# A change to a kernel

A Trainium2 kernel in Tile for eight cores. Each change is traced through the code before it is run; then its result is given, and at the end why.

## The inputs

From the reference program:

~~~python
kernel_name = 'mk_adj_preln_d2_adj_256_b15b07'
~~~

The reference program's inputs, by name, type and shape, before any split over the cores:

~~~text
x: bfloat16 [64, 256, 256]
adj: bfloat16 [64, 256, 256]
L0_gnn_w_se: bfloat16 [3, 256]
L0_gnn_b_se: bfloat16 [3]
L0_gnn_conv1_w: bfloat16 [256, 256, 1]
L0_gnn_bn1_g: bfloat16 [256]
L0_gnn_bn1_b: bfloat16 [256]
L0_gnn_bn1_m: bfloat16 [256]
L0_gnn_bn1_v: bfloat16 [256]
L0_gnn_conv2_w: bfloat16 [256, 256, 17]
L0_gnn_bn2_g: bfloat16 [256]
L0_gnn_bn2_b: bfloat16 [256]
L0_gnn_bn2_m: bfloat16 [256]
L0_gnn_bn2_v: bfloat16 [256]
L0_gnn_w_msg: bfloat16 [256, 256]
L0_gnn_b_msg: bfloat16 [256]
L0_gnn_w_ih: bfloat16 [768, 512]
L0_gnn_b_ih: bfloat16 [768]
L0_gnn_w_hh: bfloat16 [768, 256]
L0_gnn_b_hh: bfloat16 [768]
L1_gnn_weight: bfloat16 [512, 256]
L1_gnn_bias: bfloat16 [256]
~~~

## The kernel

This version passes the check below.

~~~python
import contextlib
from concourse import mybir, bass
from concourse.libnrt import PhysicalAddress, get_dma_mask_from_physical, logical_to_physical_core_id
AF = mybir.ActivationFunctionType
ALU = mybir.AluOpType
BF = mybir.dt.bfloat16
F32 = mybir.dt.float32
EPS = 1e-5
ARMS = 512
GROUPS = [list(range(8))]
O_W2, O_SL, O_GS, O_US, O_X, O_D, O_E, O_UG, O_XC = 0, 4352, 6912, 8448, 15616, 24320, 35200, 44992, 102336
def input_shard_spec():
    sh = ("core_a", "core_b", "hbm")
    return {"x": (sh, None, None), "adj": (sh, None, None), "L0_gnn_conv2_w": ("core_a", "hbm", None),
            "L0_gnn_w_ih": ("core_a", ("core_b", "hbm")), "L0_gnn_w_hh": ("core_a", "core_b")}
def send_to_rank0(tc, cc, sem, dst, src):
    for arm in tc.SwitchCoreId([mybir.EngineType.Pool], n=ARMS):
        rank = arm.logical % 8
        to = logical_to_physical_core_id(arm.logical - rank, arm.node_id_4)
        pa = PhysicalAddress.from_phys(to, node_id=arm.node_id_4)
        cc.remote_dma(dst[:, rank], src, remote_sem=sem, pid=pa.pnc, routing_id=pa.rid,
                      dma_engine_mask=get_dma_mask_from_physical(arm.pa.phys, to))
        if rank == 0:
            peers = [logical_to_physical_core_id(arm.logical + r, arm.node_id_4) for r in range(8)]
            total = sum(bin(get_dma_mask_from_physical(p, to)).count("1") for p in peers)
            cc.wait_inc(sem, total, acquire=[dst])
class Stream:
    def __init__(self, gen, t0, t1, work, after=(), lag=0.0):
        self.gen, self.t0, self.t1, self.work = gen, t0, t1, work
        self.after, self.lag = after, lag
        self.spent = self.ready = 0.0
        self.end = None
    def due(self):
        return self.t0 + (self.t1 - self.t0) * self.spent / self.work
    def start(self):
        if any(a.end is None for a in self.after):
            return None
        return max([self.ready] + [a.end + self.lag for a in self.after])
def schedule(streams):
    now = 0.0
    live = list(streams)
    while live:
        starts = [(st.start(), st) for st in live]
        starts = [(t, st) for t, st in starts if t is not None]
        now = max(now, min(t for t, _ in starts))
        st = min((x for t, x in starts if t <= now), key=lambda x: x.due())
        try:
            cost, delay = next(st.gen)
            now += cost
            st.spent += cost
            st.ready = now + delay
        except StopIteration:
            st.end = max(st.ready, 0.0)
            live.remove(st)
def chain(*gs):
    for g in gs:
        yield from g
def drain(g):
    for _ in g:
        pass
def kernel(tc, ins, outs):
    nc = tc.nc
    x, adj, out = ins["x"], ins["adj"], outs[0]
    NS = 8
    NP = NS // 2
    U = 34
    L = 8 * U
    sub, add, mult = ALU.subtract, ALU.add, ALU.mult
    PE = mybir.EngineType.PE
    with contextlib.ExitStack() as stack:
        cst = stack.enter_context(tc.sbuf_pool(name="cst", bufs=1))
        wk = stack.enter_context(tc.sbuf_pool(name="wk", bufs=2))
        ps = stack.enter_context(tc.psum_pool(name="ps", bufs=1))
        ov = stack.enter_context(tc.sbuf_pool(name="ov", bufs=1))
        def mmt(name="mm"):
            return ps.tile([128, 512], F32, name=name, tag="mm", bufs=6)
        def tpt(name="tp"):
            return ps.tile([128, 1024], BF, name=name, tag="tp", bufs=2)
        idn = cst.tile([128, 128], BF, name="idn")
        mhalf = cst.tile([128, 4], F32, name="mhalf")
        x_sb = cst.tile([128, 16, 256], BF, name="x_sb")
        xr = x[:, :, :].rearrange("b (t p) d -> p (b t) d", p=128)
        ar = adj[:, :, :].rearrange("b (t p) d -> p (b t) d", p=128)
        w2 = ov.tile([128, 128, 17], BF, name="w2", offset=O_W2)
        vec = cst.tile([128, 32], BF, name="vec")
        vrow = {}
        for nm in ("bn1_v", "bn2_v", "bn1_g", "bn2_g", "bn1_m", "bn2_m", "bn1_b", "bn2_b", "b_ih", "b_hh"):
            vrow[nm] = 2 * len(vrow) if nm != "b_hh" else 22
        row = 28
        def vload(eng, nm):
            src = ins["L0_gnn_" + nm]
            n = src.shape[0] // 128
            eng.dma_start(out=vec[:, vrow[nm]:vrow[nm] + n], in_=src[:].rearrange("(r p) -> p r", p=128))
        w1 = ov.tile([128, 2, 256], BF, name="w1", offset=O_D)
        wse = ov.tile([128, 256], BF, name="wse", offset=O_E + 8704)
        bse = cst.tile([128, 3], BF, name="bse")
        wm = ov.tile([128, 2, 256], BF, name="wm", offset=O_E + 7680)
        adj_sb = ov.tile([128, NP, 4, 256], BF, name="adj_sb", offset=O_XC)
        bmb = cst.tile([128, 256], BF, name="bmb")
        brow = cst.tile([128, 256], BF, name="brow")
        wg = ov.tile([128, 2, 3, 128], BF, name="wg", offset=O_D + 8704)
        wl1 = cst.tile([128, 4, 256], BF, name="wl1")
        SLR = [ov.tile([128, 1280], BF, name="SLR%d" % h, offset=(O_SL, O_XC + 4096)[h]) for h in range(2)]
        SL = [t[:, 0:1024].rearrange("p (s t m) -> p s t m", s=4, t=2) for t in SLR]
        SR = [t[:, 1024:1280].rearrange("p (t s c) -> p t s c", t=2, s=4) for t in SLR]
        def xload(eng, a, b):
            eng.dma_start(out=x_sb[:, a:b, :], in_=xr[:, a:b, :])
        xload(nc.sync, 0, 4)
        vload(nc.scalar, "bn2_v")
        vload(nc.sync, "bn1_v")
        vload(nc.scalar, "bn2_g")
        xload(nc.sync, 4, 8)
        nc.scalar.dma_start(out=w1[:], in_=ins["L0_gnn_conv1_w"][:, :, :].rearrange("(t p) i k -> p t (i k)", p=128))
        nc.sync.dma_start(out=w2[:], in_=ins["L0_gnn_conv2_w"][:, :, :])
        vload(nc.scalar, "bn1_g")
        for j, nm in enumerate(("w_ih", "w_hh")):
            nc.sync.dma_start(out=wg[:, j], in_=ins["L0_gnn_" + nm][:, :].rearrange("(t p) i -> p t i", p=128))
        nc.scalar.dma_start(out=wm[:], in_=ins["L0_gnn_w_msg"][:, :].rearrange("(t p) i -> p t i", p=128))
        xload(nc.sync, 8, 16)
        nc.gpsimd.memset(idn[:], 0.0)
        nc.gpsimd.affine_select(out=idn[:], in_=idn[:], compare_op=ALU.not_equal, fill=1.0, base=0,
                                pattern=[[-1, 128]], channel_multiplier=1)
        nc.gpsimd.memset(mhalf[:], -0.5)
        nc.gpsimd.memset(wse[:], 0.0)
        nc.vector.memset(brow[:], 0.0)
        vload(nc.scalar, "b_ih")
        vload(nc.scalar, "b_hh")
        nc.scalar.dma_start(out=wse[0:3, :], in_=ins["L0_gnn_w_se"][:, :])
        for nm in ("bn1_m", "bn1_b", "bn2_m", "bn2_b"):
            vload(nc.gpsimd, nm)
        nc.scalar.dma_start(out=bse[:], in_=ins["L0_gnn_b_se"][:].unsqueeze(0).to_broadcast([128, 3]))
        nc.sync.dma_start(out=bmb[:], in_=ins["L0_gnn_b_msg"][:].unsqueeze(0).to_broadcast([128, 256]))
        nc.sync.dma_start(out=brow[0:1, :], in_=ins["L1_gnn_bias"][:].unsqueeze(0))
        nc.vector.memset(SLR[0][:], 0.0)
        def late_loads():
            nc.vector.memset(wl1[:, 0, 0:2], 0.0)
            yield
            nc.sync.dma_start(out=wl1[:], in_=ins["L1_gnn_weight"][:, :].rearrange("(t p) i -> p t i", p=128))
        X = [ov.tile([128, 2, 4, L], BF, name="X%d" % h, offset=O_X + 4352 * h) for h in range(2)]
        D = ov.tile([128, 2, 10, L], BF, name="D", offset=O_D)
        E = ov.tile([128, 2, 9, L], BF, name="E", offset=O_E)
        e0 = cst.tile([128, 128], BF, name="e0")
        def diag(h):
            v = SLR[h][:, 0:1152].rearrange("p (s x) -> p s x", x=288)
            return v[:, :, 0:256].rearrange("p s (t m) -> p s t m", t=2)
        def ones(h):
            nc.gpsimd.memset(diag(h)[:, :, :, 9:11], 1.0)
            nc.gpsimd.memset(SR[h][:, :, :, 11:13], 1.0)
        def fills():
            for h in range(2):
                xv = X[h][:].rearrange("p e q (r u) -> p (e q r) u", u=U)
                nc.gpsimd.memset(xv[:, :, 0:1], 0.0)
                nc.gpsimd.memset(xv[:, :, U - 1:U], 0.0)
                if h == 0:
                    ones(0)
                yield
            nc.gpsimd.memset(e0[:], 0.0)
            nc.gpsimd.memset(e0[0:1, :], 1.0)
            yield
        P1 = tc.manual_schedule(engines={PE, mybir.EngineType.SP, mybir.EngineType.DVE, mybir.EngineType.Pool, mybir.EngineType.Activation})
        P1.__enter__()
        bnv = cst.tile([128, 4], F32, name="bnv")
        sc = cst.tile([128, 4], F32, name="sc")
        bi = cst.tile([128, 4], F32, name="bi")
        sco = cst.tile([128, 1], F32, name="sco")
        vT = cst.tile([128, 32], F32, name="vT")
        brz = cst.tile([128, 4], F32, name="brz")
        bih, bhh = vrow["b_ih"], vrow["b_hh"]
        pid = nc.vector.partition_id()
        spid = nc.sync.snap(nc.sync.partition_id())
        g8 = nc.vector.snap((pid % 4 // 2) * 8)
        ot = nc.vector.snap(pid // 4)
        def vectors():
            nc.vector.tensor_scalar(bnv[:], vec[:, 0:4], EPS, None, op0=add)
            nc.gpsimd.tensor_tensor(bnv[:], bnv[:], mhalf[:], op=ALU.pow)
            yield
            nc.vector.tensor_tensor(sc[:], bnv[:], vec[:, 4:8], op=mult)
            nc.vector.tensor_copy(sco[:], sc[:, bass.ds(ot + 2, 1)])
            yield
            nc.vector.tensor_tensor(bi[:], sc[:], vec[:, 8:12], op=mult)
            nc.vector.tensor_tensor(bi[:], vec[:, 12:16], bi[:], op=sub)
            yield
            nc.vector.tensor_copy(vT[:, bih:28], vec[:, bih:28])
            nc.vector.tensor_tensor(brz[:], vec[:, bih:bih + 4], vec[:, bhh:bhh + 4], op=add)
            yield
        US = ov.tile([128, 28, 128], BF, name="US", offset=O_US)
        CUT = (0, 3, 6, 9, 19, 28)
        UG = [ov.tile([128, 8, 128 * (b - a)], BF, name="UG%d" % q, offset=O_UG + 2048 * a) for q, (a, b) in enumerate(zip(CUT, CUT[1:]))]
        SLOT = (16, 19, 22, 25, 9, 3, 6, 12, 0, 15)
        GS = ov.tile([128, 768], BF, name="GS", offset=O_GS)
        G = cst.tile([128, 8, 768], BF, name="G")
        def wihT(k, c):
            return G[:, 4 * (c // 384) + k, c % 384:c % 384 + 128]
        def whhT(k, c):
            return G[:, 4 * (c // 384) + 2 * k, 384 + c % 384:512 + c % 384]
        def cweights():
            w2c = wk.tile([128, 128, 8], BF, name="w2c", tag="gT")
            w2t = wk.tile([128, 128], BF, name="w2t", tag="pb")
            nc.vector.tensor_scalar(w2c[:], w2[:, :, bass.ds(g8, 8)], sco[:, 0:1], None, op0=mult)
            nc.vector.tensor_scalar(w2t[:], w2[:, :, 16], sco[:, 0:1], None, op0=mult)
            yield
            tp = tpt()
            for k in range(8):
                nc.tensor.transpose(tp[:, k * 128:(k + 1) * 128], w2c[:, :, k], idn[:])
            nc.scalar.activation(US[:, 16:28].rearrange("p (k x) o -> p x k o", x=3)[:, 0:2],
                                 tp[:].rearrange("p (x k o) -> p x k o", x=2, k=4), AF.Copy)
            tp = tpt()
            nc.tensor.transpose(tp[:, 0:128], w2t[:], idn[:])
            yield
            c6 = US[:, 16:28].rearrange("p (a x) o -> p a x o", x=6)
            c3 = US[:, 0:15].rearrange("p (a x) o -> p a x o", x=3)
            ctx = tc.collective(replica_groups=GROUPS, shared_outs=[u[:] for u in UG] + [G[:]], sems=6, alternate_barrier_sems=True)
            cc = ctx.__enter__()
            def send(q):
                a, b = CUT[q], CUT[q + 1]
                cc.remote_dma_broadcast_einops(UG[q][:], US[:, a:b].rearrange("p k o -> p (k o)"),
                                               remote_sem=cc.sems[q], repeat="R p f -> S p R f")
            nc.vector.tensor_tensor(c3[:, 1:3, 0:2], US[:, 16:22].rearrange("p (a x) o -> p a x o", x=3)[:, :, 0:2],
                                    US[:, 22:28].rearrange("p (a x) o -> p a x o", x=3)[:, :, 0:2], op=add)
            nc.vector.tensor_tensor(US[:, 0:2], US[:, 3:5], US[:, 6:8], op=add)
            nc.vector.tensor_tensor(c3[:, 0:3, 2], c3[:, 0:3, 0], c3[:, 0:3, 1], op=add)
            send(0)
            hold = ov.tile([128, 8], BF, name="hold", offset=O_XC)
            nc.vector.tensor_copy(hold[:], US[:, 2, 0:8])
            for p in range(0, NP, 2):
                nc.sync.dma_start(out=adj_sb[:, p:p + 2].rearrange("p a t d -> p (a t) d"), in_=ar[:, 4 * p:4 * p + 8, :])
            yield
            send(1)
            send(2)
            nc.vector.tensor_copy(US[:, 15], tp[:, 0:128])
            nc.vector.tensor_tensor(c3[:, 3:5, 0:2], c6[:, :, 0:2], c6[:, :, 3:5], op=add)
            nc.vector.tensor_tensor(c3[:, 3:5, 2], c3[:, 3:5, 0], c3[:, 3:5, 1], op=add)
            t3 = US[:, 16:28].rearrange("p (a x) o -> p a x o", x=3)
            nc.vector.tensor_tensor(t3[:, :, 2], t3[:, :, 0], t3[:, :, 1], op=add)
            send(3)
            send(4)
            for q in range(5):
                cc.wait_inc(cc.sems[q], 16, acquire=[UG[q][:]])
            yield
            cc.remote_dma_broadcast_einops(G[:], GS[:], remote_sem=cc.sems[5], repeat="R p f -> S p R f")
            cc.wait_inc(cc.sems[5], 16, acquire=[G[:]])
            ctx.__exit__(None, None, None)
            yield
        def wmat(m, x, v, i, o):
            sl = SLOT[m] + x
            q = max(j for j in range(5) if CUT[j] <= sl)
            c = (sl - CUT[q]) * 128
            return UG[q][:, 4 * o + 2 * v + i, c:c + 128]
        def copy(eng, o, i):
            if eng is nc.scalar:
                nc.scalar.activation(o, i, AF.Copy)
            else:
                nc.vector.tensor_copy(o, i)
        def wtrans(dst, src, nk, no, engs):
            for k0 in range(nk):
                tp = tpt()
                for o in range(no):
                    nc.tensor.transpose(tp[:, o * 128:(o + 1) * 128], src[:, o, k0 * 128:(k0 + 1) * 128], idn[:])
                copy(engs[k0 % len(engs)], dst[:, k0, :], tp[:, 0:no * 128])
                yield 0.066 * no, 0.2
        w1T = cst.tile([128, 2, 256], BF, name="w1T")
        wmT = cst.tile([128, 2, 256], BF, name="wmT")
        wsT = cst.tile([128, 2, 4], BF, name="wsT")
        def ln_stats(src, t0, nt):
            g = ln_steps(src, t0, nt)
            next(g)
            return next(g)
        def ln_steps(src, t0, nt):
            st = wk.tile([128, 4, 6], F32, name="st")
            mv = wk.tile([128, 4, 2], F32, name="mv")
            rs = wk.tile([128, 4], F32, name="rs")
            for t in range(nt // 2):
                nc.vector.bn_stats(st[:, t, :], src[:, t0 + t, :])
            yield
            for t in range(nt // 2, nt):
                nc.vector.bn_stats(st[:, t, :], src[:, t0 + t, :])
            for t in range(nt):
                nc.vector.bn_aggr(mv[:, t, :], st[:, t, :])
            nc.vector.tensor_scalar(rs[:, 0:nt], mv[:, 0:nt, 1], EPS, None, op0=add)
            nc.gpsimd.tensor_tensor(rs[:, 0:nt], rs[:, 0:nt], mhalf[:, 0:nt], op=ALU.pow)
            yield mv, rs
        def ln_apply(src, dst, t0, nt, mv, rs, pool_tiles=(), act_tiles=()):
            if pool_tiles or act_tiles:
                nm = wk.tile([128, 4], F32, name="nm")
                nc.vector.scalar_tensor_tensor(nm[:, 0:nt], mv[:, 0:nt, 0], -1.0, rs[:, 0:nt], op0=mult, op1=mult)
            for t in range(nt):
                if t in pool_tiles:
                    nc.gpsimd.tensor_scalar(dst[:, t, :], src[:, t0 + t, :], rs[:, t:t + 1], nm[:, t:t + 1],
                                            op0=mult, op1=add)
                elif t in act_tiles:
                    nc.scalar.activation(dst[:, t, :], src[:, t0 + t, :], AF.Identity, scale=rs[:, t:t + 1], bias=nm[:, t:t + 1])
                else:
                    nc.vector.tensor_scalar(dst[:, t, :], src[:, t0 + t, :], mv[:, t, 0:1], rs[:, t:t + 1], op0=sub, op1=mult)
        hT = [cst.tile([128, 2, 1024], BF, name="hT%d" % h) for h in range(2)]
        def head(p):
            lg = ln_steps(x_sb, 4 * p, 4)
            next(lg)
            if p in (1, 2):
                yield
            mv, rs = next(lg)
            yield
            xn = wk.tile([128, 4, 256], BF, name="xn", tag="f32")
            ln_apply(x_sb, xn, 4 * p, 4, mv, rs, pool_tiles=(3,), act_tiles=(2,))
            yield
            tp = tpt()
            for i in range(2):
                for t in range(4):
                    nc.tensor.transpose(tp[:, i * 512 + t * 128:i * 512 + (t + 1) * 128], xn[:, t, i * 128:(i + 1) * 128], idn[:])
            if p == 1:
                nc.vector.tensor_scalar(hT[p // 2][:, :, (p % 2) * 512:(p % 2 + 1) * 512], tp[:].rearrange("p (i n) -> p i n", i=2), 0.0, None, op0=ALU.max)
            else:
                nc.scalar.activation(hT[p // 2][:, :, (p % 2) * 512:(p % 2 + 1) * 512], tp[:].rearrange("p (i n) -> p i n", i=2), AF.Relu)
            yield 0.5, 1.3
            for o in range(2):
                acc = mmt()
                for k in range(2):
                    nc.tensor.matmul(acc[:], w1T[:, k, o * 128:(o + 1) * 128], hT[p // 2][:, k, (p % 2) * 512:(p % 2 + 1) * 512],
                                     start=(k == 0), stop=(k == 1))
                s0 = 2 * (p % 2)
                nc.scalar.activation(X[p // 2][:].rearrange("p e q (i s u) -> p (e q) i s u", i=2, s=4)[:, :, o, s0:s0 + 2, 1:33],
                                     acc[:].rearrange("p (s u r) -> p r s u", s=2, r=8), AF.Relu,
                                     bias=bi[:, o:o + 1], scale=sc[:, o:o + 1])
            yield 1.05, 1.5
        def xform(h):
            V, G = nc.vector, nc.gpsimd
            xt = X[h]
            def nx(t, a, n):
                f = t[:].rearrange("p e q n -> p (e q n)")[:, a * L + 1:(a + n) * L + 1]
                return f.rearrange("p (a n) -> p a n", a=n)
            def bc(ap, n):
                return ap.unsqueeze(1).to_broadcast([128, n, L])
            def tt(eng, o, a, b):
                eng.tensor_tensor(o, a, b, op=sub)
            def ee(eng, a, b):
                tt(eng, E[:, 0, a - 1:b - 1], D[:, 0, a:b], D[:, 1, a:b])
                n = (b - a) * L - 1
                de, do, eo = (t.rearrange("p a n -> p (a n)") for t in (D[:, 0], D[:, 1], E[:, 1]))
                tt(eng, eo[:, (a - 1) * L:(a - 1) * L + n], de[:, a * L + 1:a * L + 1 + n], do[:, a * L:a * L + n])
            tt(V, E[:, 0, 0], xt[:, 0, 3], xt[:, 1, 3])
            tt(V, E[:, 1, 0:1], nx(xt, 3, 1), xt[:, 1, 3:4])
            tt(G, D[:, :, 4], xt[:, :, 1], xt[:, :, 3])
            tt(V, D[:, :, 2], xt[:, :, 2], xt[:, :, 3])
            ee(V, 2, 3)
            yield
            tt(V, D[:, 0, 3:6:2], xt[:, 1, 0:2], bc(xt[:, 0, 3], 2))
            tt(V, D[:, 1, 3:6:2], nx(xt, 0, 2), bc(xt[:, 1, 3], 2))
            tt(G, D[:, :, 0], xt[:, :, 0], xt[:, :, 1])
            tt(G, D[:, :, 1], xt[:, :, 2], xt[:, :, 1])
            ee(V, 3, 6)
            yield
            tt(V, D[:, :, 6:8], D[:, :, 0:2], D[:, :, 2:4])
            tt(V, D[:, 0, 8:10], D[:, 1, 0:2], D[:, 0, 2:4])
            tt(V, D[:, 1, 8:10], nx(D, 0, 2), D[:, 1, 2:4])
            ee(V, 6, 10)
            yield
        adjT = cst.tile([128, NS, 2, 256], BF, name="adjT")
        xnT = [cst.tile([128, 2, 1024], BF, name="xnT%d" % h) for h in range(2)]
        SLT = cst.tile([128, NS, 2, 128], BF, name="SLT")
        SRT = cst.tile([128, 2, 256], BF, name="SRT")
        def sprep(h):
            if h == 1:
                nc.vector.memset(SLR[1][:], 0.0)
                ones(1)
                yield 0.0, 0.0
            sp = mmt("sp")
            for j in range(8):
                c = j * 128
                for k in range(2):
                    nc.tensor.matmul(sp[:, j * 4:j * 4 + 4], hT[h][:, k, c:c + 128], wsT[:, k, :],
                                     start=(j == 0 and k == 0), stop=(j == 7 and k == 1), skip_group_check=True)
            s32 = wk.tile([128, 8, 3], F32, name="s32")
            nc.vector.tensor_tensor(s32[:], sp[:, 0:32].rearrange("p (j c) -> p j c", c=4)[:, :, 0:3],
                                    bse[:].unsqueeze(1).to_broadcast([128, 8, 3]), op=add)
            hl = wk.tile([128, 8, 8], BF, name="hl")
            sq = wk.tile([128, 8, 3], F32, name="sq")
            nsq = wk.tile([128, 8], F32, name="nsq")
            nc.vector.tensor_copy(hl[:, :, 0:3], s32[:])
            nc.vector.tensor_tensor(hl[:, :, 3:6], s32[:], hl[:, :, 0:3], op=sub)
            nc.vector.tensor_tensor(sq[:], s32[:], s32[:], op=mult)
            nc.vector.tensor_reduce(nsq[:], sq[:], axis=mybir.AxisListType.X, op=add, negate=True)
            nc.vector.tensor_copy(hl[:, :, 6], nsq[:])
            nc.vector.tensor_tensor(hl[:, :, 7], nsq[:], hl[:, :, 6], op=sub)
            hv = hl[:].rearrange("p (s t) c -> p s t c", t=2)
            R = SR[h].rearrange("p t s c -> p s t c")
            Lt = diag(h)
            nc.gpsimd.tensor_copy(R[:, :, :, 0:6], hv[:, :, :, 0:6])
            nc.gpsimd.tensor_copy(R[:, :, :, 6:9], hv[:, :, :, 0:3])
            nc.gpsimd.tensor_copy(R[:, :, :, 9:11], hv[:, :, :, 6:8])
            nc.gpsimd.tensor_scalar(Lt[:, :, :, 0:3], hv[:, :, :, 0:3], 2.0, None, op0=mult)
            nc.gpsimd.tensor_scalar(Lt[:, :, :, 3:9], hv[:, :, :, 0:6], 2.0, None, op0=mult)
            nc.gpsimd.tensor_copy(Lt[:, :, :, 11:13], hv[:, :, :, 6:8])
            yield 0.45, 5.0
            tp = tpt()
            for t in range(2):
                nc.tensor.transpose(tp[:, t * 128:(t + 1) * 128], SR[h][:, t].rearrange("p s c -> p (s c)"), idn[:])
            nc.vector.tensor_copy(SRT[:, h, :], tp[:, 0:256])
            tp = tpt()
            for s in range(4):
                for t in range(2):
                    c = (s * 2 + t) * 128
                    nc.tensor.transpose(tp[:, c:c + 128], SL[h][:, s, t, :], idn[:])
            nc.vector.tensor_copy(SLT[:, 4 * h:4 * h + 4, :, :].rearrange("p s t m -> p (s t m)"), tp[:])
            yield 0.66, 1.2
        def adjt(p):
            tp = tpt()
            for s in range(2):
                for m in range(2):
                    for n in range(2):
                        c = s * 512 + m * 256 + n * 128
                        nc.tensor.transpose(tp[:, c:c + 128], adj_sb[:, p, s * 2 + n, m * 128:(m + 1) * 128], idn[:])
            copy(nc.scalar, adjT[:, 2 * p:2 * p + 2, :, :].rearrange("p s m n -> p (s m n)"), tp[:])
            yield 0.53, 1.2
        def mp(p):
            AT = wk.tile([128, 2, 2, 256], BF, name="AT", tag="gT")
            msg = wk.tile([128, 2, 2, 256], BF, name="msg", tag="h2")
            for s in range(2):
                b = 2 * p + s
                dp = mmt("dp")
                for m in range(2):
                    nc.tensor.matmul(dp[:, m * 256:(m + 1) * 256], SLT[:, b, m, :], SRT[:, b // 4, :],
                                     start=(m == 0), stop=(m == 1), skip_group_check=True)
                nc.scalar.activation(AT[:, s, :, :].rearrange("p m n -> p (m n)"), dp[:], AF.Exp)
                nc.vector.tensor_tensor(AT[:, s], AT[:, s], adjT[:, b], op=mult)
                mg = mmt("mg")
                for m in range(2):
                    o = mg[:, m * 256:(m + 1) * 256]
                    for k in range(2):
                        c = b % 4 * 256 + m * 128
                        nc.tensor.matmul(o, hT[b // 4][:, k, c:c + 128], wmT[:, k, :], start=(m == 0 and k == 0), stop=(m == 1 and k == 1),
                                         skip_group_check=True)
                nc.vector.tensor_tensor(msg[:, s], mg[:].rearrange("p (m d) -> p m d", m=2),
                                        bmb[:].unsqueeze(1).to_broadcast([128, 2, 256]), op=add)
                mf = msg[:, s].rearrange("p m d -> p (m d)")
                nc.vector.tensor_scalar(mf, mf, 0.0, None, op0=ALU.max)
                yield 0.8, 0.0 if s == 0 else 2.5
            for d in range(2):
                xp = mmt("xp")
                for s in range(2):
                    for m in range(2):
                        nc.tensor.matmul(xp[:, s * 256:(s + 1) * 256], msg[:, s, m, d * 128:(d + 1) * 128], AT[:, s, m, :],
                                         start=(s == 0 and m == 0), stop=(s == 1 and m == 1), skip_group_check=True)
                copy(nc.scalar, xnT[p // 2][:, d, (p % 2) * 512:(p % 2 + 1) * 512], xp[:])
            yield 1.05, 0.7
        xcT = [ov.tile([128, 2, 1024], BF, name="xcT%d" % h, offset=O_XC + 4096 * h) for h in range(2)]
        def conv(h):
            xv = X[h][:].rearrange("p e q (i s u) -> p e q i s u", i=2, s=4)
            dv = D[:].rearrange("p e a (i s u) -> p e a i s u", i=2, s=4)
            evv = E[:].rearrange("p e a (i s u) -> p e a i s u", i=2, s=4)
            VI = [(v, i) for v in range(2) for i in range(2)]
            def shared(m, j):
                acc = mmt()
                odd = xv[:, 1, 3] if j == 0 else dv[:, 1, j + 1]
                for o in range(2):
                    for n, (v, i) in enumerate(VI):
                        nc.tensor.matmul(acc[:, o * 128:(o + 1) * 128], wmat(m, 2, v, i, o), odd[:, i, :, v:v + 32],
                                         start=(o == 0 and n == 0), stop=(o == 1 and n == 3), skip_group_check=True)
                return acc[:, 0:256]
            def comp(m, j, tap16=False):
                acc = mmt()
                for o in range(2):
                    for e in range(2):
                        for n, (v, i) in enumerate(VI):
                            nc.tensor.matmul(acc[:, o * 256 + e * 128:o * 256 + (e + 1) * 128], wmat(m, e, v, i, o), evv[:, e, j, i, :, v:v + 32],
                                             start=(o == 0 and e == 0 and n == 0), stop=(not tap16 and o == 1 and e == 1 and n == 3),
                                             skip_group_check=True)
                    if tap16:
                        for i in range(2):
                            nc.tensor.matmul(acc[:, o * 256:(o + 1) * 256], wmat(9, 0, 0, i, o), xv[:, :, m, i, :, 2:34].rearrange("p e s u -> p e s u"),
                                             start=False, stop=(o == 1 and i == 1), skip_group_check=True)
                    if o == 0:
                        yield 0.53 + 0.26 * tap16, 0.0
                return acc
            def s2(t):
                return t.rearrange("p (o n) -> p o n", o=2)
            def small(name):
                return wk.tile([128, 256], BF, name=name, bufs=1)
            e11 = wk.tile([128, 256], F32, name="e11", tag="sx", bufs=2)
            nc.scalar.activation(e11[:], shared(8, 0), AF.Copy)
            p11 = yield from comp(8, 0)
            s11 = wk.tile([128, 512], F32, name="s11", tag="f32")
            for o in range(2):
                nc.scalar.activation(s11[:, o * 256:(o + 1) * 256], p11[:, o * 256:(o + 1) * 256], AF.Identity, bias=bi[:, 2 + o:3 + o])
            yield 1.1, 0.0
            z, ea = [], []
            for m, j in ((5, 1), (6, 2)):
                t = small("ea%d" % j)
                nc.vector.tensor_tensor(t[:], shared(m, j), e11[:], op=add)
                ea.append(t)
                p = yield from comp(m, j)
                t = wk.tile([128, 512], BF, name="z%d" % j, bufs=1)
                nc.vector.tensor_tensor(t[:], p[:], s11[:], op=add)
                z.append(t)
                yield 1.1, 0.0
            hv = hT[h][:].rearrange("p o (n e q) -> p o q e n", e=2, q=4)
            ws, ec = [], []
            for m, j in ((4, 3), (7, 4)):
                ed = shared(m, j)
                for k in range(2):
                    t = small("ec%d" % (2 * (j - 3) + k))
                    nc.vector.tensor_tensor(t[:], ed, ea[k][:], op=add)
                    ec.append(t)
                p = yield from comp(m, j)
                sx = wk.tile([128, 512], BF, name="sx", bufs=2)
                nc.scalar.activation(sx[:], p[:], AF.Copy)
                for k in range(2):
                    w = wk.tile([128, 512], BF, name="w", bufs=4)
                    nc.gpsimd.tensor_tensor(w[:].rearrange("p (o e n) -> p o e n", o=2, e=2), sx[:].rearrange("p (o e n) -> p o e n", o=2, e=2),
                                            hv[:, :, 2 * (j - 3) + k], op=add)
                    nc.vector.tensor_tensor(w[:], w[:], z[k][:], op=add)
                    ws.append(w)
                yield 1.1, 0.0
            for c in range(4):
                ed = shared(c, 5 + c)
                w, t = ws[c], ec[c]
                nc.vector.tensor_tensor(t[:], ed, t[:], op=add)
                wv = w[:].rearrange("p (o e n) -> p o e n", o=2, e=2)
                nc.vector.tensor_tensor(wv, wv, s2(t[:]).unsqueeze(2).to_broadcast([128, 2, 2, 128]), op=add)
                acc = yield from comp(c, 5 + c, True)
                y = wk.tile([128, 512], BF, name="y")
                nc.vector.tensor_tensor(y[:], acc[:], w[:], op=add)
                nc.scalar.activation(xcT[h][:].rearrange("p o (n e q) -> p q o e n", e=2, q=4)[:, c],
                                     y[:].rearrange("p (o e n) -> p o e n", o=2, e=2), AF.Relu)
                yield 1.33, 0.0
        every = [ov.tile([128, 8, 512], BF, name="ev%d" % b, offset=8192 * b) for b in range(NS)]
        GT = {}
        CC = {}
        def cc_of(g):
            if g not in CC:
                if g - 1 in CC:
                    CC[g - 1][0].__exit__(None, None, None)
                ctx = tc.collective(replica_groups=GROUPS, shared_outs=[e[:] for e in every[GRP[g][0]:GRP[g][1]]], sems=GRP[g][1] - GRP[g][0],
                                    alternate_barrier_sems=True)
                CC[g] = (ctx, ctx.__enter__())
            return CC[g][1]
        GRP = ((0, 2), (2, 8))
        def gates(grp):
            w = 256 * len(grp)
            h = grp[0] // 4
            N = slice(grp[0] % 4 * 256, grp[0] % 4 * 256 + w)
            hp = [(whhT, k, hT[h][:, k, N]) for k in range(2)]
            xnp_ = [(wihT, 2 + k, xnT[h][:, k, N]) for k in range(2)]
            xcp = [(wihT, k, xcT[h][:, k, N]) for k in range(2)]
            gT = wk.tile([128, 2, 512], BF, name="gT")
            for j, b in enumerate(grp):
                GT[b] = (gT, j)
            def gate(c0, parts):
                acc = mmt()
                n = len(parts)
                for j, (wt, kt, rhs) in enumerate(parts):
                    nc.tensor.matmul(acc[:, 0:w], wt(kt, c0), rhs, start=(j == 0), stop=(j == n - 1))
                return acc[:, 0:w]
            def tmp(name, dt=BF, tag=None):
                return wk.tile([128, 512], dt, name=name, tag=tag or name)[:, 0:w]
            for o in range(2):
                pr = gate(o * 128, hp + xnp_ + xcp)
                r = tmp("r")
                nc.scalar.activation(r, pr, AF.Sigmoid, bias=brz[:, o:o + 1])
                yield 1.58 * len(grp) / 2, 0.0
                pg = gate(512 + o * 128, hp)
                q = tmp("q")
                nc.vector.scalar_tensor_tensor(q, pg, vT[:, bhh + 4 + o:bhh + 5 + o], r, op0=add, op1=mult)
                pn = gate(512 + o * 128, xnp_ + xcp)
                npre = tmp("npre", F32, "f32")
                nc.vector.tensor_tensor(npre, pn, q, op=add)
                nn = tmp("nn")
                nc.scalar.activation(nn, npre, AF.Tanh, bias=vT[:, bih + 4 + o:bih + 5 + o])
                yield 1.58 * len(grp) / 2, 0.0
                pz = gate(256 + o * 128, hp + xnp_ + xcp)
                z = tmp("z", tag="r")
                nc.scalar.activation(z, pz, AF.Sigmoid, bias=brz[:, 2 + o:3 + o])
                d = tmp("d", tag="q")
                ee = nc.gpsimd if grp[0] == 0 else nc.vector
                ee.tensor_tensor(d, hT[h][:, o, N], nn, op=sub)
                ee.tensor_tensor(d, d, z, op=mult)
                ee.tensor_tensor(gT[:, o, 0:w], d, nn, op=add)
                yield 1.58 * len(grp) / 2, 0.0 if o == 0 else 6.0 if grp[0] == 0 else 3.0 if len(grp) == 2 else 2.4
        def post(b):
            gT, j = GT[b]
            g = 0 if b < GRP[0][1] else 1
            cc = cc_of(g)
            sem = cc.sems[b - GRP[g][0]]
            tp = tpt()
            for t in range(2):
                for o in range(2):
                    nc.tensor.transpose(tp[:, t * 256 + o * 128:t * 256 + (o + 1) * 128],
                                        gT[:, o, j * 256 + t * 128:j * 256 + (t + 1) * 128], idn[:])
            x1 = wk.tile([128, 2, 256], BF, name="x1", bufs=4)
            nc.vector.tensor_tensor(x1[:], tp[:, 0:512].rearrange("p (t d) -> p t d", t=2), x_sb[:, 2 * b:2 * b + 2, :], op=add)
            xn = wk.tile([128, 2, 256], BF, name="xn2", tag="y")
            ln_apply(x1, xn, 0, 2, *ln_stats(x1, 0, 2))
            yield 0.26, 4.8
            tp = tpt()
            for i in range(2):
                for t in range(2):
                    nc.tensor.transpose(tp[:, i * 256 + t * 128:i * 256 + (t + 1) * 128], xn[:, t, i * 128:(i + 1) * 128], idn[:])
            h2 = wk.tile([128, 2, 256], BF, name="h2", bufs=3, tag="h2s")
            nc.scalar.activation(h2[:].rearrange("p i n -> p (i n)"), tp[:, 0:512], AF.Relu)
            yield 0.26, 1.0
            pp = mmt()
            for m in range(2):
                for k in range(2):
                    nc.tensor.matmul(pp[:, m * 256:(m + 1) * 256], h2[:, k, m * 128:(m + 1) * 128],
                                     wl1[:, 2 + k, :], start=(m == 0 and k == 0), stop=(m == 1 and k == 1), skip_group_check=True)
            pb = wk.tile([128, 2, 256], BF, name="pb")
            nc.scalar.activation(pb[:].rearrange("p m f -> p (m f)"), pp[:], AF.Copy)
            po = mmt()
            for n in range(2):
                o = po[:, n * 256:(n + 1) * 256]
                nc.tensor.matmul(o, e0[:], brow[:], start=(n == 0), stop=False, skip_group_check=True)
                for k in range(2):
                    nc.tensor.matmul(o, h2[:, k, n * 128:(n + 1) * 128], wl1[:, k, :], start=False, stop=False, skip_group_check=True)
            yield 1.31, 0.0
            for n in range(2):
                o = po[:, n * 256:(n + 1) * 256]
                for m in range(2):
                    nc.tensor.matmul(o, adjT[:, b, m, n * 128:(n + 1) * 128], pb[:, m, :], start=False,
                                     stop=(n == 1 and m == 1), skip_group_check=True)
            res = wk.tile([128, 512], BF, name="res", bufs=3)
            nc.vector.scalar_tensor_tensor(res[:], po[:], 0.0, x1[:].rearrange("p t d -> p (t d)"), op0=ALU.max, op1=add)
            ev = every[b]
            send_to_rank0(tc, cc, sem, ev[:], res[:])
            dst = out[:, :, :].rearrange("(r b) (t p) d -> p r b t d", r=8, p=128)[:, :, b]
            with tc.If(spid == 0):
                for t in range(2):
                    nc.sync.dma_start(out=dst[:, :, t], in_=ev[:, :, t * 256:(t + 1) * 256])
            yield 0.53, 0.0
        def small():
            tp = [ps.tile([128, 1024], BF, name="tps", tag="mm", bufs=6) for _ in range(2)]
            for k in range(2):
                nc.tensor.transpose(tp[0][:, 512 + k * 128:640 + k * 128], wse[:, k * 128:(k + 1) * 128], idn[:])
                for o in range(2):
                    nc.tensor.transpose(tp[0][:, k * 256 + o * 128:k * 256 + (o + 1) * 128], wm[:, o, k * 128:(k + 1) * 128], idn[:])
            yield
            for j in range(6):
                nc.tensor.transpose(tp[1][:, j * 128:(j + 1) * 128], wg[:, j // 3, j % 3], idn[:])
            yield
            nc.vector.tensor_copy(wsT[:], tp[0][:, 512:768].rearrange("p (k c) -> p k c", k=2)[:, :, 0:4])
            yield
            nc.scalar.activation(wmT[:].rearrange("p k o -> p (k o)"), tp[0][:, 0:512], AF.Copy)
            nc.vector.tensor_copy(GS[:], tp[1][:, 0:768])
            yield
        def xformb():
            drain(xform(1))
            yield 0.0, 0.0
        v, cw, h0, h1 = vectors(), cweights(), head(0), head(1)
        tr = wtrans(w1T, w1, 2, 2, [nc.scalar])
        h2_, h3_ = head(2), head(3)
        fl, sm, xf, ca, sp0, sp1 = fills(), small(), xform(0), conv(0), sprep(0), sprep(1)
        next(v)
        next(h0)
        next(v)
        drain(tr)
        next(h1)
        next(h0)
        next(cw)
        next(fl)
        next(h1)
        next(h0)
        next(cw)
        next(sm)
        next(h1)
        next(v)
        next(cw)
        next(h0)
        next(h1)
        next(sm)
        next(cw)
        next(h1)
        drain(fl)
        drain(v)
        next(sm)
        next(h2_)
        next(xf)
        next(sp0)
        for _ in range(2):
            next(ca)
        next(h2_)
        next(xf)
        next(h2_)
        for _ in range(2):
            next(ca)
        next(h2_)
        next(sp0)
        for _ in range(2):
            next(ca)
        drain(sm)
        drain(chain(adjt(0), adjt(1)))
        next(h3_)
        next(xf)
        drain(cw)
        drain(chain(adjt(2), adjt(3)))
        next(h3_)
        next(sp1)
        drain(late_loads())
        P1.__exit__(None, None, None)
        stack.enter_context(tc.manual_schedule(engines={PE}))
        S = Stream
        def pause(t):
            yield 0.0, t
        cA = S(chain(pause(3.0), ca), 1, 22, 13.0)
        pre = S(chain(h2_, pause(2.0), h3_), 0, 6, 3)
        m0 = S(mp(0), 0, 8, 2.65)
        m1 = S(mp(1), 2, 10, 2.65)
        preB = S(sp1, 6, 10, 1.1, [pre])
        xB = S(xformb(), 21, 21, 1, [pre, cA])
        m2 = S(mp(2), 10, 18, 2.65, [pre, preB])
        m3 = S(mp(3), 11, 19, 2.65, [pre, preB])
        cB = S(conv(1), 26, 57, 18.5, [cA, xB], 6.0)
        ph2 = [cA, m0, m1, m2, m3]
        g0 = S(gates([0, 1]), 22, 38, 9.5, ph2, 1.5)
        g1 = S(gates([2, 3]), 40, 60, 9.5, [g0], -6.0)
        p = [S(post(0), 40, 42, 2.4, [g0]), S(post(1), 42, 44, 2.4, [g0])]
        p += [S(post(2), 87, 91, 2.4, [g1, *p]), S(post(3), 90, 94, 2.4, [g1, *p])]
        g2 = S(gates([4, 5]), 86, 96, 9.5, [cB, g1, m2, m3, *p[:2]], -2.5)
        g3 = S(gates([6]), 90, 95, 4.75, [g2], -3.0)
        g4 = S(gates([7]), 95, 100, 4.75, [g3], -2.4)
        p += [S(post(4), 90, 98, 2.4, [g2, *p[:2]]), S(post(5), 93, 103, 2.4, [g2, *p[:2]])]
        p += [S(post(6), 95, 155, 2.4, [g3, *p[:2]])]
        p += [S(post(7), 88, 90, 2.4, [g4, *p[:2]])]
        schedule([pre, m0, m1, cA, xB, preB, m2, m3, cB, g0, g1, g2, g3, g4, *p])
        CC[1][0].__exit__(None, None, None)
~~~

## The check

Each version is built for the chip and then run in the instruction-level simulator with its race detector on. The run must end, and the outputs must be finite and agree with the reference within bounds. A version can fail by a data race, a semaphore race, a deadlock, NaN or inf, wrong values, a read of memory that it has not written, or a refusal by the build. The simulator fills memory that was never written with NaN and refuses most reads of bytes that still belong to an earlier tile. Tile gives a tile its slot at its first write; tiles of one tag take their slots in the order in which the code first writes them, while other ready work may be reordered; a deadlock over slots is found when the kernel is built. The race detector takes semaphore waits and drains, with what follows from them, as order. Queue order serves between TensorE's matmuls and transposes, except in the row-tile case below; on another engine it does not order a compute instruction's write after an earlier compute instruction's read, whatever the distance. It also counts as data races, when nothing orders them, two engines on one PSUM bank and 32-partition quadrant, reads included; two matmuls from different row tiles of one tiling mode into one bank and quadrant; and two Pool instructions in which different Q7 cores both read or both write the same 16 partitions, the cores being counted from each operand's start partition. A wait on an engine's compute instruction covers its earlier compute instructions. Most reads of SBUF or PSUM bytes last written under another tensor's name are refused, padding included.

## Change 1, to the kernel above

~~~diff
--- before.py
+++ after.py
@@ -100,7 +100,7 @@
         brow = cst.tile([128, 256], BF, name="brow")
         wg = ov.tile([128, 2, 3, 128], BF, name="wg", offset=O_D + 8704)
         wl1 = cst.tile([128, 4, 256], BF, name="wl1")
-        SLR = [ov.tile([128, 1280], BF, name="SLR%d" % h, offset=(O_SL, O_XC + 4096)[h]) for h in range(2)]
+        SLR = [ov.tile([128, 1280], BF, name="SLR%d" % h, offset=O_SL) for h in range(2)]
         SL = [t[:, 0:1024].rearrange("p (s t m) -> p s t m", s=4, t=2) for t in SLR]
         SR = [t[:, 1024:1280].rearrange("p (t s c) -> p t s c", t=2, s=4) for t in SLR]
         def xload(eng, a, b):
@@ -300,7 +300,7 @@
             mv, rs = next(lg)
             yield
             xn = wk.tile([128, 4, 256], BF, name="xn", tag="f32")
-            ln_apply(x_sb, xn, 4 * p, 4, mv, rs, pool_tiles=(3,), act_tiles=(2,))
+            ln_apply(x_sb, xn, 4 * p, 4, mv, rs, pool_tiles=(3,) if p != 2 else (), act_tiles=(2,))
             yield
             tp = tpt()
             for i in range(2):
@@ -677,18 +677,15 @@
         next(h2_)
         next(xf)
         next(h2_)
-        for _ in range(2):
+        for _ in range(4):
             next(ca)
         next(h2_)
+        drain(chain(adjt(0), adjt(1)))
         next(sp0)
-        for _ in range(2):
-            next(ca)
         drain(sm)
-        drain(chain(adjt(0), adjt(1)))
         next(h3_)
         next(xf)
         drain(cw)
-        drain(chain(adjt(2), adjt(3)))
         next(h3_)
         next(sp1)
         drain(late_loads())
@@ -699,12 +696,13 @@
             yield 0.0, t
         cA = S(chain(pause(3.0), ca), 1, 22, 13.0)
         pre = S(chain(h2_, pause(2.0), h3_), 0, 6, 3)
-        m0 = S(mp(0), 0, 8, 2.65)
+        aT = S(chain(adjt(2), adjt(3)), 3, 9, 1.1)
+        m0 = S(mp(0), 1, 8, 2.65)
         m1 = S(mp(1), 2, 10, 2.65)
         preB = S(sp1, 6, 10, 1.1, [pre])
         xB = S(xformb(), 21, 21, 1, [pre, cA])
-        m2 = S(mp(2), 10, 18, 2.65, [pre, preB])
-        m3 = S(mp(3), 11, 19, 2.65, [pre, preB])
+        m2 = S(mp(2), 10, 18, 2.65, [pre, preB, aT])
+        m3 = S(mp(3), 11, 19, 2.65, [pre, preB, aT])
         cB = S(conv(1), 26, 57, 18.5, [cA, xB], 6.0)
         ph2 = [cA, m0, m1, m2, m3]
         g0 = S(gates([0, 1]), 22, 38, 9.5, ph2, 1.5)
@@ -717,5 +715,5 @@
         p += [S(post(4), 90, 98, 2.4, [g2, *p[:2]]), S(post(5), 93, 103, 2.4, [g2, *p[:2]])]
         p += [S(post(6), 95, 155, 2.4, [g3, *p[:2]])]
         p += [S(post(7), 88, 90, 2.4, [g4, *p[:2]])]
-        schedule([pre, m0, m1, cA, xB, preB, m2, m3, cB, g0, g1, g2, g3, g4, *p])
+        schedule([pre, aT, m0, m1, cA, xB, preB, m2, m3, cB, g0, g1, g2, g3, g4, *p])
         CC[1][0].__exit__(None, None, None)
~~~

### Trace

1. The diff, hunk by hunk.
 - `SLR`: both tiles now get `offset=O_SL` in pool `ov`. `SLR1` leaves `O_XC + 4096`.
 - `head`: for `p == 2`, `pool_tiles` is `()`, so tile t=3 of `xn` leaves Pool.
 - Prologue: four `next(ca)` run together, `adjt(0)`/`adjt(1)` come before the second `next(sp0)`, and `adjt(2)`/`adjt(3)` are removed.
 - Streams: a new `aT` runs `adjt(2)`, `adjt(3)`; `m0` starts at t0=1; `m2`, `m3` wait for `aT`.
 - `schedule` list: `aT` is second.

2. Bytes of `SLR`. One tile is 1280 x 2 = 2560 bytes, so both cover 4352..6912. `w2` is 128·17·2 = 4352 bytes and ends at 4352; `GS` starts at 6912. The only new sharing in the early phase is between `SLR0` and `SLR1`. Is `SLR0` still read after `SLR1` is written? Accessors of `SLR0` are the early memset, `ones(0)` in `fills`, the Pool copies in the first `next(sp0)`, and the transposes of `SR[0]` and `SL[0]` in the second `next(sp0)`. `SLR1` is first written by `nc.vector.memset(SLR[1][:], 0.0)` in the first `next(sp1)`. The new prologue has `next(sp0)`, `drain(sm)`, `next(h3_)`, `next(xf)`, `drain(cw)`, `next(h3_)`, `next(sp1)`. Every reader of `SLR0` is therefore written earlier, and the DVE memset waits for PE instructions that stand ahead of it and need nothing from it.

3. Are all of `SLR1`'s bytes written under its own name? The memset covers all 1280 columns, then `ones(1)` and the copies of `sprep(1)` overwrite parts. The transposes read `SL[1]` (columns 0..1023) and `SR[1]` (1024..1279), all inside the memset.

4. The new place also lies under `every[0]` (0..8192), which peers write in `post(0)`. `SLR1` is last read in the second step of `preB`. `post(0)` is after `g0`, `g0` after `ph2`, which holds `m2`, and `m2` is after `preB`. So the reads precede the entry of the collective that names `ev0` in `shared_outs`. `SLR0`, `GS` and part of `w2` stand under the same tile, so the kind of dependency is not new; how the collective's barrier is emitted is not printed.

5. `head(2)`. With `act_tiles=(2,)`, `nm` is still computed. Tile 3 takes `nc.vector.tensor_scalar(... mv[:, t, 0:1], rs[:, t:t + 1], op0=sub, op1=mult)`: SBUF operands and two fp32 [P,1] scalars of one dtype, which the Trainium skill requires in its VectorE page. All four tiles of `xn` are written. `rs` comes from Pool, and Tile supplies that wait.

6. Four `next(ca)` together: do steps 3 to 6 of `conv(0)` find their inputs? Steps 3 and 4 use (m,j)=(5,1): `dv[:, 1, 2]` and E index 1, both from xform step 1 (`D[:, :, 2]`, `ee(V, 2, 3)`). Steps 5 and 6 use (6,2): `dv[:, 1, 3]` and E index 2, from xform step 2 (`D[:, 1, 3:6:2]`, `ee(V, 3, 6)`). Both `next(xf)` stand before the four calls. The weights for m=8, 5, 6 sit in slots 0, 3, 6 of `UG`, whose `wait_inc` is in the fourth `next(cw)`, earlier still.

7. Slots in the all-engine ordered part. Tag `f32` (2): xn0, xn1, s11, xn2, xn3. `s11` is written in ca step 2 and last read in step 6; xn3 is written in the second `next(h3_)`, afterwards. xn2 takes xn1's slot, read long before. Tag `tp` (2): head 2, adjt(0), adjt(1), then two of `sp0`; each is copied out within its own step. Tag `mm` (6): the two `tps` stay until `drain(sm)`, while `sp` and the pairs of ca hold at most two more. No cycle arises. `adjt(0)` on PE needs only the adj DMA, issued on SP in the third `next(cw)`.

8. The serious question: `adj_sb` is 8192 bytes at `O_XC`, 102336..110528, and `xcT[0]` covers its first 4096. `adj_sb` is one tile, now read by `adjt(2)` and `adjt(3)` after the prologue. Does `xcT[0]` get its first write before `adjt(3)` in code order? That write is in step 12 of `conv(0)` (steps 7 to 10 finish (4,3) and (7,4); 11 and 12 are c=0). The schedule must be run.

9. By hand, with `now` after each step:
 - `pre` 1.05 (ready 2.55), `m0` 1.85, `cA` pause (ready 4.85), `m1` 2.65, `pre` pause (ready 4.65).
 - `aT` due 3 beats `m0` 3.11: `adjt(2)`, 3.18, ready 4.38, due 5.89.
 - `m0` 3.98, `m1` 4.78, `pre` 5.28, `cA` steps 7 and 8 to 6.91, `pre` 7.96, `cA` steps 9 and 10 to 9.59 with spent 3.26, due 1+21·3.26/13 = 6.27.
 - `pre` ends. `m0` due 5.23 runs to 10.64. Then `aT` 5.89, `preB` 6, `cA` 6.27: `aT` wins and issues `adjt(3)`, 11.17.
 - `preB` 11.62, `cA` step 11 to 12.41, `m1` 13.46, `cA` step 12 to 14.79.

10. So `adjt(3)` stands before step 11, and the first `xcT[0]` write comes after every reader of `adj_sb`. The margin is 0.38 in due, but the schedule is fixed arithmetic at build time. The ACT write waits for PE transposes already ahead in PE order, so it cannot lock.

11. Do `m2`, `m3` and `sprep(1)` follow their producers? `aT` ends with `end` 12.37 and `preB` at 18.77; `m2` first runs near 19.7, so `adjT[:, 4:8]` and `SLT[:, 4:8]` are written earlier. `m0` and `m1` need `adjT[:, 0:4]`, `SLT[:, 0:4]`, `wmT`, all from the prologue. The second step of `sp1` runs after `pre`, which fills the second half of `hT[1]`; the prologue fills the first.

12. Later order: `cA` ends at 25.01, `xB` and `m3` near 27, `g0` starts at 29.3, and `cB` not before 33.1, after `xB`. `xcT[1]` is written only by `cB`. For tag `gT`, `m2`/`m3` take the slots of `m0`/`m1`, whose last matmuls were issued by 13.5; `g2` still waits for posts 0 and 1, and posts 2 and 3 (due 87, 90) fall within `g2` and its 3.0 delay, ahead of `g3`'s writes. The ordering conditions of the late streams are not altered.

13. Weighing: no fault was found. The riskiest access is the late read of `adj_sb` by `adjt(3)` against `xcT[0]`, closed by `aT` due 5.89 against `cA` 6.27 at now 10.64; next is the `SLR1` memset, closed by `next(sp0)` ahead of `next(sp1)`. The forecast is a pass, with some doubt left for the late ordering.

Verdict before the run: it passes the check (chance of passing: 88 in 100).

### Result

The version passed the check.

## Why change 1 passed

A near version read memory that it had not written, or went out of bounds:

~~~text
concourse.bass_interp.WorkerFailure: Worker process crashed during simulation: 1 (exit code 1), 2 (exit code 1), 3 (exit code 1), 4 (exit code 1), 5 (exit code 1), 6 (exit code 1), 7 (exit code 1), 8 (exit code 1)
Worker 1 raised RuntimeError: Attempt to read data for sbuf tensor adjT_182 (id: 46) accessed memory that's uninitialized
(The other workers' errors are in this exception's `raised`, and on stderr.)
~~~

From that version to this one:

~~~diff
--- before.py
+++ after.py
@@ -681,4 +681,5 @@
             next(ca)
         next(h2_)
+        drain(chain(adjt(0), adjt(1)))
         next(sp0)
         drain(sm)
@@ -696,11 +697,11 @@
         cA = S(chain(pause(3.0), ca), 1, 22, 13.0)
         pre = S(chain(h2_, pause(2.0), h3_), 0, 6, 3)
-        aT = S(chain(adjt(0), adjt(1), adjt(2), adjt(3)), 0, 9, 2.2)
+        aT = S(chain(adjt(2), adjt(3)), 3, 9, 1.1)
         m0 = S(mp(0), 1, 8, 2.65)
         m1 = S(mp(1), 2, 10, 2.65)
         preB = S(sp1, 6, 10, 1.1, [pre])
         xB = S(xformb(), 21, 21, 1, [pre, cA])
-        m2 = S(mp(2), 10, 18, 2.65, [pre, preB])
-        m3 = S(mp(3), 11, 19, 2.65, [pre, preB])
+        m2 = S(mp(2), 10, 18, 2.65, [pre, preB, aT])
+        m3 = S(mp(3), 11, 19, 2.65, [pre, preB, aT])
         cB = S(conv(1), 26, 57, 18.5, [cA, xB], 6.0)
         ph2 = [cA, m0, m1, m2, m3]
~~~

The easiest place to break is `adjT`. Tile makes a read wait for a write that the code emits earlier, and `schedule` fixes emission at build time, so an `mp` emitted before its `adjt` reads bytes with no writer.

The near version put all four `adjt` into `aT`, with no edge to any `mp`. By hand, `pre` takes 0 to 1.05, `adjt(0)` runs to 1.58 and is ready again at 2.78, and `mp(0)` runs to 2.38. At 2.38 `m1` (due 2) is emitted while `adjt(1)` cannot be. Likely, then, `mp(1)` reads `adjT[:, 2]` unwritten. The message names only `adjT_182`, not the pair.

This version drains `adjt(0)` and `adjt(1)` in the prologue, filling `adjT[:, 0:4]` before `m0` and `m1`. `m2` and `m3` now list `aT` in `after`, so `adjT[:, 4:8]` is also written first.

Late `adjt(2)` and `adjt(3)` need `adj_sb` intact. Their 4096 bytes start at `O_XC + 4096`, where `SLR1` stood. Its memset in `next(sp1)` now goes to `O_SL`. In the kernel before change 1, `adjt(2)` and `adjt(3)` ran ahead of that memset. `xcT[0]`, over the lower half, is first written at conv step 12, after `adjt(3)`.

The rule comes from the code and the check.

On a chip. No chip run of this version is shown, and a pass in the simulator leaves that open.

The trace in hindsight. Step 11 decided it: `adjT[:, 0:4]` comes "from the prologue", and `m2` first runs near 19.7, after `aT` ended at 12.37. Steps 9 and 10 settle `adj_sb` against `xcT[0]`; the times recount.

Step 10, "The margin is 0.38 in due", is false for the write. That is the gap to step 11 (6.27 against 5.89). The first `xcT[0]` write is in step 12, due 7.54, so the gap is 1.65.

Step 7, "needs only the adj DMA", is false: `adjt(0)` also needs `idn` and a free `tp` slot.

Step 4, "part of `w2`", is false: `w2` ends at 4352, so all of it lies under `every[0]`, while `GS`, which ends at 8448, lies there only in part.

Step 13 calls `adjt(3)` against `xcT[0]` the riskiest access, but the two share no byte: `adjt(3)` reads from `O_XC + 6144` up, and `xcT[0]` ends at `O_XC + 4096`. Their order counts only if `adj_sb` is released as a whole tile, which is not printed.

Omitted: `SLR1` leaving the upper half of `adj_sb`.

Step 4 rested on an unprinted barrier, and step 12 placed posts 2 and 3 without running the schedule. The pass settles both for the simulator.

To carry over. When a producer moves from a fixed prologue into a scheduled stream, run the schedule by hand until each consumer's first step, and check that an `after` edge or the prologue puts every producer first. Check too that nothing else takes its source bytes before the later read.
